# A change to a kernel

A Trainium2 kernel in Tile for eight cores. Each change is traced through the code before it is run; then its result is given, and at the end why.

## The inputs

From the reference program:

~~~python
kernel_name = 'mk_flamingo_gated_d1_seqx_r2_9a1a53'
~~~

The reference program's inputs, by name, type and shape, before any split over the cores:

~~~text
x: bfloat16 [8, 512, 512]
ctx_1024: bfloat16 [8, 512, 512]
g_xattn: bfloat16 [1]
g_ffn: bfloat16 [1]
L0_xattn_w_sim: bfloat16 [1536]
L0_xattn_b_sim: bfloat16 [1]
L0_xattn_W_qv: bfloat16 [2048, 512]
L0_xattn_b_qv: bfloat16 [512]
L0_ffn_Wq: bfloat16 [512, 512]
L0_ffn_Wk: bfloat16 [512, 512]
L0_ffn_Ws: bfloat16 [512, 40]
L0_ffn_Wd: bfloat16 [512, 40]
L0_ffn_Wv: bfloat16 [5, 512, 64]
L0_ffn_Wo: bfloat16 [5, 64, 512]
~~~

## The kernel

This version passes the check below.

~~~python
import concourse.bass as bass
import concourse.tile as tile
from concourse import mybir
from concourse.libnrt import get_dma_mask_from_physical, logical_to_physical_core_id, PhysicalAddress
from concourse.masks import make_identity
BF = mybir.dt.bfloat16
F32 = mybir.dt.float32
ALU = mybir.AluOpType
ACTF = mybir.ActivationFunctionType
AX = mybir.AxisListType
ENG = mybir.EngineType
NT, D, H, E_, DH = 4, 512, 8, 5, 64
SHIFT = 35.0
def input_shard_spec():
    b = ("core_a", "core_b", "hbm")
    return {"x": (b, None, None), "ctx_1024": (b, None, None)}
def kernel(tc, ins, outs):
    nc = tc.nc
    out = outs[0]
    x, ctx = ins["x"], ins["ctx_1024"]
    with (
        tc.sbuf_pool(name="const", bufs=1) as cp,
        tc.sbuf_pool(name="work", bufs=2) as wp,
        tc.sbuf_pool(name="stat", bufs=4) as sp,
        tc.psum_pool(name="pst", bufs=2) as pst,
        tc.psum_pool(name="psa", bufs=2) as psa,
    ):
        x_sb = cp.tile([128, NT, D], BF, name="x_sb")
        c_sb = cp.tile([128, NT, D], BF, name="c_sb")
        x_v = x[0].rearrange("(p n) d -> p n d", n=NT)
        c_v = ctx[0].rearrange("(p n) d -> p n d", n=NT)
        wrow = cp.tile([12, 128], BF, name="wrow")
        bq = cp.tile([1, D], BF, name="bq")
        gg = cp.tile([128, 2], BF, name="gg")
        for t, v in ((x_sb, x_v), (c_sb, c_v)):
            for n in range(0, NT, 2):
                nc.sync.dma_start(t[:, n], v[:, n])
                nc.scalar.dma_start(t[:, n + 1], v[:, n + 1])
        nc.sync.dma_start(wrow[:], ins["L0_xattn_w_sim"].rearrange("(c p) -> c p", p=128))
        nc.sync.dma_start(gg[:, 0:1], ins["g_xattn"].rearrange("(o d) -> o d", o=1).broadcast_to([128, 1]))
        wqv = cp.tile([128, 4, NT, D], BF, name="wqv")
        wqv_src = ins["L0_xattn_W_qv"].rearrange("(a c p) d -> a p c d", a=4, p=128)
        nc.sync.dma_start(wqv[:, 0], wqv_src[0])
        nc.sync.dma_start(bq[:], ins["L0_xattn_b_qv"].rearrange("(o d) -> o d", o=1))
        nc.sync.dma_start(gg[:, 1:2], ins["g_ffn"].rearrange("(o d) -> o d", o=1).broadcast_to([128, 1]))
        for a in (3, 1, 2):
            nc.sync.dma_start(wqv[:, a], wqv_src[a])
        wv = cp.tile([128, NT, 400], BF, name="wv")
        for c in range(NT):
            nc.sync.dma_start(
                wv[:, c, 0:320].rearrange("p (e k) -> p e k", e=E_),
                ins["L0_ffn_Wv"][:, c * 128 : (c + 1) * 128, :].rearrange("e p k -> p e k"),
            )
        nc.sync.dma_start(wv[:, :, 320:360], ins["L0_ffn_Ws"].rearrange("(c p) g -> p c g", p=128))
        nc.sync.dma_start(wv[:, :, 360:400], ins["L0_ffn_Wd"].rearrange("(c p) g -> p c g", p=128))
        wqk = cp.tile([128, 2, NT, D], BF, name="wqk")
        nc.sync.dma_start(wqk[:, 0], ins["L0_ffn_Wq"].rearrange("(c p) d -> p c d", p=128))
        nc.sync.dma_start(wqk[:, 1], ins["L0_ffn_Wk"].rearrange("(c p) d -> p c d", p=128))
        wo = cp.tile([128, 3, D], BF, name="wo")
        wo_src = ins["L0_ffn_Wo"].rearrange("e k d -> (e k) d")
        nc.sync.dma_start(wo[:, 0:2, :], wo_src[0:256].rearrange("(c p) d -> p c d", p=128))
        nc.sync.dma_start(wo[0:64, 2, :], wo_src[256:320])
        warm = cp.tile([128, D], BF, name="warm")
        idf = cp.tile([128, 128], F32, name="idf")
        ident = cp.tile([128, 128], BF, name="ident")
        ones_r = cp.tile([1, 128], F32, name="ones_r")
        ones_b = cp.tile([128, 128], BF, name="ones_b")
        v_sb = cp.tile([128, NT, H, 65], BF, name="v_sb")
        mhalf = cp.tile([128, 1], F32, name="mhalf")
        nshift = cp.tile([128, 1], F32, name="nshift")
        dummy = cp.tile([128, 1], F32, name="dummy")
        wcol = cp.tile([128, 12], F32, name="wcol")
        w1b = cp.tile([128, 4], BF, name="w1b")
        e_sb = cp.tile([128, NT, D], BF, name="e_sb")
        eT = cp.tile([128, NT, D], BF, name="eT")
        cT = cp.tile([128, NT, D], BF, name="cT")
        epT = cp.tile([128, NT, D], BF, name="epT")
        tg = cp.tile([128, 2], F32, name="tg")
        tbq = cp.tile([1, D], BF, name="tbq")
        w1s = cp.tile([128, NT, D], BF, name="w1s")
        w4s = cp.tile([128, NT, D], BF, name="w4s")
        w14 = w4s
        nm = cp.tile([128, NT], F32, name="nm")
        pT = cp.tile([128, NT, NT, 128], BF, name="pT")
        hqT = cT
        ehT = epT
        x2 = cp.tile([128, NT, D], F32, name="x2")
        xnT = cp.tile([128, NT, 4, 128], BF, name="xnT")
        qk = cp.tile([128, NT, 2, 4, 128], BF, name="qk")
        mask_o = cp.tile([128, NT, H, E_, 2], BF, name="mask_o")
        fin = cp.tile([128, NT, D], BF, name="fin")
        stage = cp.tile([128, 7, NT, D], BF, name="stage")
        pTx = cp.tile([128, NT, NT, H, 128], BF, name="pTx")
        def sl(it):
            return slice(it * 128, (it + 1) * 128)
        with tc.manual_schedule(engines={ENG.PE, ENG.Activation, ENG.DVE, ENG.Pool}):
            nc.vector.memset(warm[:], 0)
            make_identity(nc, idf[:])
            nc.vector.memset(mhalf[:], -0.5)
            nc.vector.memset(nshift[:], -SHIFT)
            nc.scalar.activation(dummy[:], mhalf[:], ACTF.Exp)
            nc.vector.memset(ones_r[:], 1.0)
            nc.vector.memset(ones_b[:], 1.0)
            nc.vector.memset(v_sb[:, :, :, 64:65], 1.0)
            nc.vector.tensor_copy(ident[:], idf[:])
            def warmup(n):
                for _ in range(n):
                    nc.tensor.matmul(wm[:], warm[:, 0:128], warm[:])
            wm = psa.tile([128, D], F32, name="wm", tag="a")
            warmup(9)
            def bn(src):
                st = sp.tile([128, 6], F32, name="st")
                nc.vector.bn_stats(st[:], src)
                return st
            def rstd(mv, n):
                rs = sp.tile([128, n], F32, name="rs")
                nc.gpsimd.tensor_scalar(rs[:], mv[:, :, 1], 1e-5, None, ALU.add)
                nc.gpsimd.tensor_tensor(rs[:], rs[:], mhalf[:, 0:1].to_broadcast([128, n]), ALU.pow)
                return rs
            def aggr(st):
                mv = sp.tile([128, 1, 2], F32, name="mv")
                nc.vector.bn_aggr(mv[:, 0], st[:])
                return mv[:, 0], rstd(mv, 1)
            def apply(it, mv, rs):
                n = it % 2
                nc.vector.tensor_scalar(
                    e_sb[:, it, :], x_sb[:, it, :], mv[:, n, 0:1], rs[:, n : n + 1], ALU.subtract, ALU.mult
                )
            mva = sp.tile([128, 2, 2], F32, name="mva")
            mvb = sp.tile([128, 2, 2], F32, name="mvb")
            b0 = bn(x_sb[:, 0, :])
            b1 = bn(x_sb[:, 1, :])
            nc.vector.bn_aggr(mva[:, 0], b0[:])
            b2 = bn(x_sb[:, 2, :])
            nc.vector.bn_aggr(mva[:, 1], b1[:])
            rsa = rstd(mva, 2)
            b3 = bn(x_sb[:, 3, :])
            nc.vector.bn_aggr(mvb[:, 0], b2[:])
            nc.vector.bn_aggr(mvb[:, 1], b3[:])
            rsb = rstd(mvb, 2)
            apply(0, mva, rsa)
            apply(1, mva, rsa)
            apply(2, mvb, rsb)
            apply(3, mvb, rsb)
            with tc.psum_pool(name="psE", bufs=4) as psE:
                wm = psE.tile([128, D], F32, name="wm2", tag="s")
                for it in range(NT):
                    tag, pool = ("t", pst) if it < 2 else ("a", psa)
                    pt = pool.tile([128, 4, 128], BF, name="ptc", tag=tag)
                    for c in range(4):
                        nc.tensor.transpose(pt[:, c, :], c_sb[:, it, c * 128 : (c + 1) * 128], ident[:])
                    nc.scalar.copy(cT[:, :, sl(it)], pt[:])
                    warmup(1)
                warmup(2)
                wps = psE.tile([128, 12], BF, name="wps", tag="s")
                nc.tensor.transpose(wps[:], wrow[:], ident[0:12, 0:12])
                nc.scalar.copy(wcol[:], wps[:])
                nc.scalar.copy(w1b[:], wps[:, 0:4])
                nc.scalar.activation(tg[:, 0:1], gg[:, 0:1], ACTF.Tanh)
                sims = []
                def sim_tile(it, cs):
                    if cs[0] == 0:
                        st_ = psE.tile([128, D], F32, name="sim", tag="s")
                        sims.append(st_)
                    for c in cs:
                        nc.tensor.matmul(sims[it][:], epT[:, c, sl(it)], cT[:, c, :], start=c == 0, stop=c == NT - 1)
                pts = []
                for c in range(NT):
                    tag, pool = ("t", pst) if c < 2 else ("a", psa)
                    pt = pool.tile([128, NT, 128], BF, name="pte", tag=tag)
                    pts.append(pt)
                    for it in range(NT):
                        nc.tensor.transpose(pt[:, it, :], e_sb[:, it, c * 128 : (c + 1) * 128], ident[:])
                    if c % 2 == 0:
                        nc.vector.tensor_scalar(
                            epT[:, c, :], pt[:], wcol[:, 8 + c : 9 + c], wcol[:, 4 + c : 5 + c], ALU.mult, ALU.add
                        )
                    else:
                        nc.scalar.activation(
                            epT[:, c, :], pt[:], ACTF.Identity, scale=wcol[:, 8 + c : 9 + c], bias=wcol[:, 4 + c : 5 + c]
                        )
                for it in range(NT):
                    sim_tile(it, (0,))
                for it in range(NT):
                    sim_tile(it, (1, 2, 3))
                for c in range(2):
                    nc.vector.tensor_copy(eT[:, c, :], pts[c][:])
                    nc.scalar.copy(eT[:, 2 + c, :], pts[2 + c][:])
                for c in range(NT):
                    nc.gpsimd.tensor_scalar(w1s[:, c, :], wqv[:, 0, c, :], tg[:, 0:1], None, ALU.mult)
                nc.gpsimd.tensor_scalar(tbq[:], bq[:], tg[0:1, 0:1], None, ALU.mult)
                e1 = psa.tile([128, NT], F32, name="e1", tag="a")
                for it in range(NT):
                    for c in range(NT):
                        nc.tensor.matmul(
                            e1[:, it : it + 1], eT[:, c, sl(it)], w1b[:, c : c + 1], start=c == 0, stop=c == NT - 1
                        )
                wm = psa.tile([128, D], F32, name="wm", tag="a")
                ps, ss, rcs, dgs = {}, {}, {}, {}
                def mx(it):
                    nc.vector.tensor_reduce(nm[:, it : it + 1], sims[it][:], AX.X, ALU.max, negate=True)
                def ex(it):
                    ps[it] = wp.tile([128, D], BF, name="p", bufs=4)
                    ss[it] = sp.tile([128, 1], F32, name="s")
                    nc.scalar.activation(ps[it][:], sims[it][:], ACTF.Exp, bias=nm[:, it : it + 1], accum_out=ss[it][:])
                def rc(it):
                    rcs[it] = sp.tile([128, 1], F32, name="r")
                    nc.vector.reciprocal(rcs[it][:], ss[it][:])
                def dg(it):
                    dgs[it] = wp.tile([128, 128], BF, name="dg")
                    nc.vector.tensor_scalar(dgs[it][:], ident[:], rcs[it][:], None, ALU.mult)
                def ptr(it):
                    tag, pool = ("t", pst) if it < 2 else ("s", psE)
                    pt = pool.tile([128, 4, 128], F32, name="ptp", tag=tag)
                    for c in range(4):
                        nc.tensor.matmul(pt[:, c, :], ps[it][:, c * 128 : (c + 1) * 128], dgs[it][:])
                    return pt
                for it in range(3):
                    mx(it)
                    ex(it)
                rc(0)
                dg(0)
                mx(3)
                ex(3)
                pt0 = ptr(0)
                warmup(1)
                nc.scalar.copy(pT[:, 0], pt0[:])
                rc(1)
                rc(2)
                dg(1)
                pt1 = ptr(1)
                dg(2)
                pt2 = ptr(2)
                z = cp.tile([128, NT], F32, name="z")
                nc.vector.tensor_tensor(z[:], e1[:], nm[:], ALU.subtract)
                rc(3)
                zm = cp.tile([128, 1], F32, name="zm")
                nc.vector.tensor_reduce(zm[:], z[:], AX.X, ALU.max)
                dg(3)
                zr = psa.tile([1, 128], F32, name="zr", tag="a")
                nc.tensor.matmul(zr[:], zm[:], idf[:])
                nc.vector.tensor_copy(pT[:, 1], pt1[:])
                pt3 = ptr(3)
                nc.scalar.copy(pT[:, 2], pt2[:])
                zx = cp.tile([1, 1], F32, name="zx")
                nc.vector.tensor_reduce(zx[:], zr[:], AX.X, ALU.max, negate=True)
                zb = psa.tile([128, 1], F32, name="zb", tag="a")
                nc.tensor.matmul(zb[:], ones_r[:], zx[:])
                nc.vector.tensor_copy(pT[:, 3], pt3[:])
                nz = cp.tile([128, 1], F32, name="nz")
                nc.vector.tensor_copy(nz[:], zb[:])
                u = cp.tile([128, NT], BF, name="u")
                nc.scalar.activation(u[:], z[:], ACTF.Exp, bias=nz[:])
                def hq_mm(dc, hf):
                    hs = slice(hf * 256, hf * 256 + 256)
                    hq = psE.tile([128, 2, 128], F32, name="hq", tag="s")
                    for jt in range(NT):
                        nc.tensor.matmul(
                            hq[:], c_sb[:, jt, dc * 128 : (dc + 1) * 128], pT[:, 2 * hf : 2 * hf + 2, jt, :],
                            start=jt == 0, stop=jt == NT - 1,
                        )
                    nc.scalar.activation(
                        hqT[:, dc, hs], hq[:].rearrange("p a b -> p (a b)"), ACTF.Identity, scale=tg[:, 0:1]
                    )
                def eh(dc, hf):
                    hs = slice(hf * 256, hf * 256 + 256)
                    nc.vector.tensor_tensor(ehT[:, dc, hs], eT[:, dc, hs], hqT[:, dc, hs], ALU.mult)
                hq_mm(0, 0)
                hq_mm(1, 0)
                hb = psa.tile([128, 5], F32, name="hb", tag="a")
                for it in range(NT):
                    nc.tensor.matmul(hb[:, 4:5], ones_b[:], u[:, it : it + 1], start=it == 0, stop=it == NT - 1)
                for dc in range(NT):
                    for it in range(NT):
                        nc.tensor.matmul(
                            hb[:, dc : dc + 1], e_sb[:, it, dc * 128 : (dc + 1) * 128], u[:, it : it + 1],
                            start=it == 0, stop=it == NT - 1,
                        )
                rt = cp.tile([128, 1], F32, name="rt")
                nc.vector.reciprocal(rt[:], hb[:, 4:5])
                hcb = cp.tile([128, NT], F32, name="hcb")
                nc.vector.tensor_scalar(hcb[:], hb[:, 0:4], rt[:], tg[:, 0:1], ALU.mult, ALU.mult)
                hq_mm(2, 0)
                eh(0, 0)
                eh(1, 0)
                hq_mm(3, 0)
                for c in (2, 3, 0, 1):
                    nc.vector.tensor_scalar(w4s[:, c, :], wqv[:, 3, c, :], hcb[:, c : c + 1], None, ALU.mult)
                    if c >= 2:
                        nc.gpsimd.tensor_tensor(w14[:, c, :], w4s[:, c, :], w1s[:, c, :], ALU.add)
                eh(2, 0)
                eh(3, 0)
                for c in (0, 1):
                    nc.vector.tensor_tensor(w14[:, c, :], w4s[:, c, :], w1s[:, c, :], ALU.add)
                for dc in range(NT):
                    hq_mm(dc, 1)
                    eh(dc, 1)
                nc.scalar.activation(tg[:, 1:2], gg[:, 1:2], ACTF.Tanh)
            with tc.psum_pool(name="pss", bufs=2) as pss:
                hcqs, xns, ths, xvs, gls = {}, {}, {}, {}, {}
                def hcq_mm(it, parts=(0, 1, 2)):
                    for gi in parts:
                        src, w = ((hqT, wqv[:, 1]), (ehT, wqv[:, 2]), (eT, w14))[gi]
                        if gi == 0:
                            hcqs[it] = psa.tile([128, D], F32, name="hcq", tag="a")
                            nc.tensor.matmul(hcqs[it][:], ident[:], x_sb[:, it, :], start=True, stop=False)
                            nc.tensor.matmul(hcqs[it][:], ones_b[0:1, :], tbq[:], start=False, stop=False)
                        for c in range(NT):
                            nc.tensor.matmul(
                                hcqs[it][:], src[:, c, sl(it)], w[:, c, :], start=False, stop=gi == 2 and c == NT - 1
                            )
                lns = {}
                def ln2a(it):
                    mv, rs = aggr(bn(hcqs[it][:]))
                    nb = sp.tile([128, 1], F32, name="nb")
                    nc.vector.tensor_scalar(nb[:], mv[:, 0:1], -1.0, None, ALU.mult)
                    nc.gpsimd.tensor_tensor(nb[:], nb[:], rs[:], ALU.mult)
                    lns[it] = nb, rs
                def ln2b(it):
                    nb, rs = lns[it]
                    xns[it] = xn = wp.tile([128, D], BF, name="xn")
                    nc.scalar.activation(xn[:], hcqs[it][:], ACTF.Identity, bias=nb[:], scale=rs[:])
                def x2c(it):
                    nc.vector.tensor_copy(x2[:, it, :], hcqs[it][:])
                def xn_tr(it):
                    pt = pst.tile([128, 4, 128], BF, name="ptx", tag="t")
                    for c in range(4):
                        nc.tensor.transpose(pt[:, c, :], xns[it][:, c * 128 : (c + 1) * 128], ident[:])
                    nc.scalar.copy(xnT[:, it], pt[:])
                grp = {0: (0, 0, 2), 1: (0, 1, 2), 2: (2, 0, 1), 3: (3, 0, 1)}
                def xv_mm(it):
                    g, n, ng = grp[it]
                    if n == 0:
                        gls[g] = (
                            wp.tile([128, ng, 16, E_], F32, name="gl", tag=f"gl{ng}"),
                            wp.tile([128, ng, 8, E_], F32, name="th", tag=f"th{ng}"),
                        )
                    gl, th = gls[g]
                    pv = pst.tile([128, 400], F32, name="pv", tag="t")
                    for c in range(NT):
                        nc.tensor.matmul(pv[:], xnT[:, it, c, :], wv[:, c, :], start=c == 0, stop=c == NT - 1)
                    xvs[it] = xv = wp.tile([128, 320], BF, name="xv")
                    nc.scalar.copy(xv[:], pv[:, 0:320])
                    nc.scalar.activation(
                        th[:, n], pv[:, 320:360].rearrange("p (g e) -> p g e", e=E_), ACTF.Tanh, scale=0.5
                    )
                    nc.vector.tensor_copy(gl[:, n], pv[:, 320:400].rearrange("p (g e) -> p g e", e=E_))
                wves = {}
                def gates(g):
                    gl, th = gls[g]
                    ng = grp[g][2]
                    m1 = wp.tile([128, ng, 16], F32, name="m1", tag=f"m1{ng}")
                    nc.vector.tensor_reduce(m1[:], gl[:], AX.X, ALU.max)
                    nc.vector.tensor_scalar(th[:], th[:], 0.5, 0.5, ALU.mult, ALU.add)
                    eq = wp.tile([128, ng, 16, E_], F32, name="eq", tag=f"eq{ng}")
                    nc.vector.tensor_tensor(
                        eq[:], gl[:], m1[:].unsqueeze(3).to_broadcast([128, ng, 16, E_]), ALU.is_ge
                    )
                    nc.vector.scalar_tensor_tensor(eq[:], eq[:], -1e30, gl[:], ALU.mult, ALU.add)
                    m2 = wp.tile([128, ng, 16], F32, name="m2", tag=f"m2{ng}")
                    nc.vector.tensor_reduce(m2[:], eq[:], AX.X, ALU.max)
                    mk = wp.tile([128, ng, 8, E_], F32, name="mk", tag=f"mk{ng}")
                    nc.vector.tensor_tensor(
                        mk[:], gl[:, :, 0:8, :], m2[:, :, 0:8].unsqueeze(3).to_broadcast([128, ng, 8, E_]), ALU.is_ge
                    )
                    nc.vector.tensor_tensor(mk[:], mk[:], th[:], ALU.mult)
                    for n in range(ng):
                        nc.vector.tensor_tensor(
                            mask_o[:, g + n],
                            gl[:, n, 8:16, :].unsqueeze(3).to_broadcast([128, 8, E_, 2]),
                            m2[:, n, 8:16].unsqueeze(2).unsqueeze(3).to_broadcast([128, 8, E_, 2]),
                            ALU.is_ge,
                        )
                    wves[g] = wve = wp.tile([128, 8 * ng, E_, 2], BF, name="wve", tag=f"wve{ng}")
                    nc.vector.tensor_copy(
                        wve[:],
                        mk[:].rearrange("p t h e -> p (t h) e").unsqueeze(3).to_broadcast([128, 8 * ng, E_, 2]),
                    )
                def vmul(it):
                    xv, wve = xvs[it], wves[grp[it][0]]
                    h0 = grp[it][1] * 8
                    pr = wp.tile([128, E_, 8, DH], BF, name="pr")
                    for e in (4, 0, 1, 2, 3):
                        (nc.gpsimd if e == 4 else nc.vector).tensor_tensor(
                            pr[:, e].rearrange("p h (a b) -> p h a b", b=2),
                            xv[:, e * 64 : (e + 1) * 64].rearrange("p (a b) -> p a b", b=2).unsqueeze(1).to_broadcast([128, 8, 32, 2]),
                            wve[:, h0 : h0 + 8, e, :].unsqueeze(2).to_broadcast([128, 8, 32, 2]),
                            ALU.mult,
                        )
                    nc.vector.tensor_tensor(pr[:, 0:2], pr[:, 0:2], pr[:, 2:4], ALU.add)
                    nc.vector.tensor_tensor(pr[:, 0], pr[:, 0], pr[:, 1], ALU.add)
                    (nc.vector if it == 3 else nc.gpsimd).tensor_tensor(
                        v_sb[:, it, :, 0:64], pr[:, 0], pr[:, 4], ALU.add
                    )
                def qk_mm(it, a, eng):
                    pq = pst.tile([128, 4, 128], F32, name="pq", tag="t")
                    for hp in range(4):
                        for c in range(NT):
                            nc.tensor.matmul(
                                pq[:, hp, :], wqk[:, a, c, hp * 128 : (hp + 1) * 128], xnT[:, it, c, :],
                                start=c == 0, stop=c == NT - 1,
                            )
                    if eng is nc.scalar:
                        nc.scalar.copy(qk[:, it, a], pq[:])
                    else:
                        eng.tensor_copy(qk[:, it, a], pq[:])
                pTv = pTx[:].rearrange("p i j (hp par) n -> p i j par hp n", par=2)
                def score(it, jt):
                    sc = pss.tile([128, 2, 4, 128], F32, name="sc", tag="sc")
                    for hp in range(4):
                        for par in range(2):
                            ps_ = slice(par * 64, par * 64 + 64)
                            nc.tensor.matmul(sc[:, par, hp, :], qk[ps_, jt, 1, hp, :], qk[ps_, it, 0, hp, :])
                    nc.scalar.activation(pTv[:, it, jt], sc[:], ACTF.Exp, bias=nshift[:], scale=0.125)
                ats, cts = {}, {}
                def pvmul(it, a):
                    if a == 0:
                        ats[it] = (
                            wp.tile([128, H, DH], BF, name="an"),
                            wp.tile([128, H, E_, 2], BF, name="mo"),
                            wp.tile([128, H, E_, DH], BF, name="po"),
                        )
                    an, mo, po = ats[it]
                    h0 = 4 * a
                    av = psa.tile([128, 4, 65], F32, name="av", tag="a")
                    for h in range(4):
                        for jt in range(NT):
                            nc.tensor.matmul(
                                av[:, h, :], pTx[:, it, jt, h0 + h, :], v_sb[:, jt, h0 + h, :],
                                start=jt == 0, stop=jt == NT - 1,
                            )
                    rs = sp.tile([128, 4, 1], F32, name="rs2")
                    nc.vector.reciprocal(rs[:], av[:, :, 64:65])
                    nc.scalar.copy(an[:, h0 : h0 + 4, :], av[:, :, 0:64])
                    nc.gpsimd.tensor_tensor(
                        mo[:, h0 : h0 + 4], mask_o[:, it, h0 : h0 + 4],
                        rs[:].unsqueeze(2).to_broadcast([128, 4, E_, 2]), ALU.mult,
                    )
                def pomul(it, a):
                    an, mo, po = ats[it]
                    h0 = 4 * a
                    for e in (4, 0, 1, 2, 3):
                        (nc.gpsimd if e == 4 else nc.vector).tensor_tensor(
                            po[:, h0 : h0 + 4, e, :].rearrange("p h (a b) -> p h a b", b=2),
                            an[:, h0 : h0 + 4, :].rearrange("p h (a b) -> p h a b", b=2),
                            mo[:, h0 : h0 + 4, e, :].unsqueeze(2).to_broadcast([128, 4, 32, 2]),
                            ALU.mult,
                        )
                    if it < 3:
                        for eng, es in ((nc.gpsimd, slice(4, 5)), (nc.vector, slice(0, 4))):
                            eng.tensor_tensor(
                                po[:, h0 : h0 + 2, es], po[:, h0 : h0 + 2, es], po[:, h0 + 2 : h0 + 4, es], ALU.add
                            )
                def outA(it):
                    an, mo, po = ats[it]
                    pf = po[:].rearrange("p h e k -> p h (e k)")
                    hl = list(range(8)) if it == 3 else [0, 1, 4, 5]
                    pt = pst.tile([128, 3, 128], F32, name="pct", tag="t")
                    ct = wp.tile([128, 3, 128], BF, name="ct")
                    for ch in range(3):
                        w = 64 if ch == 2 else 128
                        for n, h in enumerate(hl):
                            nc.tensor.matmul(
                                pt[0:w, ch, :], pf[:, h, ch * 128 : ch * 128 + w], ident[:],
                                start=n == 0, stop=n == len(hl) - 1,
                            )
                    nc.scalar.copy(ct[:, 0:2, :], pt[:, 0:2, :])
                    nc.scalar.copy(ct[0:64, 2, :], pt[0:64, 2, :])
                    cts[it] = ct
                def outB(it):
                    ct = cts[it]
                    nh = 2 if it == 3 else 1
                    w = D // nh
                    for n in range(nh):
                        cs = slice(n * w, (n + 1) * w)
                        fo = pst.tile([128, w], F32, name="fo", tag="t")
                        nc.tensor.matmul(fo[:], ct[:, 0, :], wo[:, 0, cs], start=True, stop=False)
                        nc.tensor.matmul(fo[:], ct[:, 1, :], wo[:, 1, cs], start=False, stop=False)
                        nc.tensor.matmul(fo[:], ct[0:64, 2, :], wo[0:64, 2, cs], start=False, stop=True)
                        nc.vector.scalar_tensor_tensor(
                            fin[:, it, cs], fo[:], tg[:, 1:2], x2[:, it, cs], ALU.mult, ALU.add
                        )
                A, V = nc.scalar, nc.vector
                hcq_mm(0)
                ln2a(0)
                x2c(0)
                ln2b(0)
                hcq_mm(1)
                ln2a(1)
                x2c(1)
                xn_tr(0)
                ln2b(1)
                hcq_mm(2)
                ln2a(2)
                x2c(2)
                xn_tr(1)
                xv_mm(0)
                xv_mm(1)
                gates(0)
                qk_mm(0, 0, A)
                ln2b(2)
                qk_mm(0, 1, A)
                vmul(0)
                qk_mm(1, 0, A)
                qk_mm(1, 1, A)
                xn_tr(2)
                score(0, 0)
                score(0, 1)
                hcq_mm(3, (0,))
                vmul(1)
                score(1, 0)
                hcq_mm(3, (1,))
                score(1, 1)
                hcq_mm(3, (2,))
                ln2a(3)
                xv_mm(2)
                gates(2)
                x2c(3)
                qk_mm(2, 0, A)
                ln2b(3)
                qk_mm(2, 1, A)
                vmul(2)
                xn_tr(3)
                score(2, 0)
                xv_mm(3)
                gates(3)
                score(0, 2)
                qk_mm(3, 0, A)
                vmul(3)
                score(1, 2)
                qk_mm(3, 1, A)
                score(0, 3)
                score(1, 3)
                score(2, 1)
                pvmul(0, 0)
                pvmul(0, 1)
                pomul(0, 0)
                pomul(0, 1)
                score(2, 2)
                pvmul(1, 0)
                pvmul(1, 1)
                score(2, 3)
                pomul(1, 0)
                outA(0)
                pomul(1, 1)
                score(3, 0)
                outB(0)
                pvmul(2, 0)
                pvmul(2, 1)
                score(3, 1)
                outA(1)
                pomul(2, 0)
                score(3, 2)
                outB(1)
                pomul(2, 1)
                score(3, 3)
                outA(2)
                pvmul(3, 0)
                pvmul(3, 1)
                outB(2)
                pomul(3, 0)
                pomul(3, 1)
                outA(3)
                outB(3)
        pieces = [(0, 0, D), (1, 0, D), (2, 0, D), (3, 0, 256), (3, 256, D)]
        with tc.collective(replica_groups=[list(range(8))], shared_outs=[stage[:]], sems=len(pieces)) as cc:
            o_v = out.rearrange("r (p n) d -> p r n d", n=NT)
            for n, (it, c0, c1) in enumerate(pieces):
                for arm in tc.SwitchCoreId([ENG.Pool, ENG.SP], n=256):
                    r = arm.logical % 8
                    base = arm.logical - r
                    dst = PhysicalAddress.from_phys(
                        logical_to_physical_core_id(base, arm.node_id_4), node_id=arm.node_id_4
                    )
                    if r:
                        cc.remote_dma(
                            stage[:, r - 1, it, c0:c1], fin[:, it, c0:c1], remote_sem=cc.sems[n], pid=dst.pnc,
                            routing_id=dst.rid, dma_engine_mask=get_dma_mask_from_physical(arm.pa.phys, dst.phys),
                        )
                    else:
                        tot = 0
                        for k in range(1, 8):
                            ph = logical_to_physical_core_id(base + k, arm.node_id_4)
                            tot += bin(get_dma_mask_from_physical(ph, dst.phys)).count("1")
                        if n == 0:
                            cc.wait_entry_barrier(synchronizes=[stage[:]])
                        cc.wait_inc(cc.sems[n], tot, acquire=[stage[:, :, it, c0:c1]])
                        nc.sync.dma_start(o_v[:, 0, it, c0:c1], fin[:, it, c0:c1])
                        nc.sync.dma_start(o_v[:, 1:8, it, c0:c1], stage[:, :, it, c0:c1])
~~~

## The check

Each version is built for the chip and then run in the instruction-level simulator with its race detector on. The run must end, and the outputs must be finite and agree with the reference within bounds. A version can fail by a data race, a semaphore race, a deadlock, NaN or inf, wrong values, a read of memory that it has not written, or a refusal by the build. The simulator fills memory that was never written with NaN and refuses most reads of bytes that still belong to an earlier tile. Tile gives a tile its slot at its first write; tiles of one tag take their slots in the order in which the code first writes them, while other ready work may be reordered; a deadlock over slots is found when the kernel is built.

## Change 1, to the kernel above

~~~diff
--- before.py
+++ after.py
@@ -11,6 +11,8 @@
 ENG = mybir.EngineType
 NT, D, H, E_, DH = 4, 512, 8, 5, 64
 SHIFT = 35.0
+R_LO, R_HI = 4e-31, 1e26
+N_OK = 32 * 128
 def input_shard_spec():
     b = ("core_a", "core_b", "hbm")
     return {"x": (b, None, None), "ctx_1024": (b, None, None)}
@@ -25,12 +27,14 @@
         tc.psum_pool(name="pst", bufs=2) as pst,
         tc.psum_pool(name="psa", bufs=2) as psa,
     ):
-        x_sb = cp.tile([128, NT, D], BF, name="x_sb")
-        c_sb = cp.tile([128, NT, D], BF, name="c_sb")
+        early = tc.sbuf_pool(name="early", bufs=1)
+        ep = early.__enter__()
+        x_sb = ep.tile([128, NT, D], BF, name="x_sb")
+        c_sb = ep.tile([128, NT, D], BF, name="c_sb")
         x_v = x[0].rearrange("(p n) d -> p n d", n=NT)
         c_v = ctx[0].rearrange("(p n) d -> p n d", n=NT)
-        wrow = cp.tile([12, 128], BF, name="wrow")
-        bq = cp.tile([1, D], BF, name="bq")
+        wrow = ep.tile([12, 128], BF, name="wrow")
+        bq = ep.tile([1, D], BF, name="bq")
         gg = cp.tile([128, 2], BF, name="gg")
         for t, v in ((x_sb, x_v), (c_sb, c_v)):
             for n in range(0, NT, 2):
@@ -38,7 +42,7 @@
                 nc.scalar.dma_start(t[:, n + 1], v[:, n + 1])
         nc.sync.dma_start(wrow[:], ins["L0_xattn_w_sim"].rearrange("(c p) -> c p", p=128))
         nc.sync.dma_start(gg[:, 0:1], ins["g_xattn"].rearrange("(o d) -> o d", o=1).broadcast_to([128, 1]))
-        wqv = cp.tile([128, 4, NT, D], BF, name="wqv")
+        wqv = ep.tile([128, 4, NT, D], BF, name="wqv")
         wqv_src = ins["L0_xattn_W_qv"].rearrange("(a c p) d -> a p c d", a=4, p=128)
         nc.sync.dma_start(wqv[:, 0], wqv_src[0])
         nc.sync.dma_start(bq[:], ins["L0_xattn_b_qv"].rearrange("(o d) -> o d", o=1))
@@ -71,17 +75,17 @@
         dummy = cp.tile([128, 1], F32, name="dummy")
         wcol = cp.tile([128, 12], F32, name="wcol")
         w1b = cp.tile([128, 4], BF, name="w1b")
-        e_sb = cp.tile([128, NT, D], BF, name="e_sb")
-        eT = cp.tile([128, NT, D], BF, name="eT")
-        cT = cp.tile([128, NT, D], BF, name="cT")
-        epT = cp.tile([128, NT, D], BF, name="epT")
+        e_sb = ep.tile([128, NT, D], BF, name="e_sb")
+        eT = ep.tile([128, NT, D], BF, name="eT")
+        cT = ep.tile([128, NT, D], BF, name="cT")
+        epT = ep.tile([128, NT, D], BF, name="epT")
         tg = cp.tile([128, 2], F32, name="tg")
-        tbq = cp.tile([1, D], BF, name="tbq")
-        w1s = cp.tile([128, NT, D], BF, name="w1s")
-        w4s = cp.tile([128, NT, D], BF, name="w4s")
+        tbq = ep.tile([1, D], BF, name="tbq")
+        w1s = ep.tile([128, NT, D], BF, name="w1s")
+        w4s = ep.tile([128, NT, D], BF, name="w4s")
         w14 = w4s
         nm = cp.tile([128, NT], F32, name="nm")
-        pT = cp.tile([128, NT, NT, 128], BF, name="pT")
+        pT = ep.tile([128, NT, NT, 128], BF, name="pT")
         hqT = cT
         ehT = epT
         x2 = cp.tile([128, NT, D], F32, name="x2")
@@ -89,7 +93,8 @@
         qk = cp.tile([128, NT, 2, 4, 128], BF, name="qk")
         mask_o = cp.tile([128, NT, H, E_, 2], BF, name="mask_o")
         fin = cp.tile([128, NT, D], BF, name="fin")
-        stage = cp.tile([128, 7, NT, D], BF, name="stage")
+        rsall = cp.tile([128, NT, H], F32, name="rsall")
+        flag = cp.tile([1, 2], mybir.dt.int32, name="flag")
         pTx = cp.tile([128, NT, NT, H, 128], BF, name="pTx")
         def sl(it):
             return slice(it * 128, (it + 1) * 128)
@@ -413,12 +418,13 @@
                             nc.tensor.matmul(sc[:, par, hp, :], qk[ps_, jt, 1, hp, :], qk[ps_, it, 0, hp, :])
                     nc.scalar.activation(pTv[:, it, jt], sc[:], ACTF.Exp, bias=nshift[:], scale=0.125)
                 ats, cts = {}, {}
-                def pvmul(it, a):
+                def pvmul(it, a, gp=nc.gpsimd):
                     if a == 0:
+                        tp, sfx = (wp, "") if gp is nc.gpsimd else (lp, "f")
                         ats[it] = (
-                            wp.tile([128, H, DH], BF, name="an"),
-                            wp.tile([128, H, E_, 2], BF, name="mo"),
-                            wp.tile([128, H, E_, DH], BF, name="po"),
+                            tp.tile([128, H, DH], BF, name="an" + sfx),
+                            tp.tile([128, H, E_, 2], BF, name="mo" + sfx),
+                            tp.tile([128, H, E_, DH], BF, name="po" + sfx),
                         )
                     an, mo, po = ats[it]
                     h0 = 4 * a
@@ -429,34 +435,34 @@
                                 av[:, h, :], pTx[:, it, jt, h0 + h, :], v_sb[:, jt, h0 + h, :],
                                 start=jt == 0, stop=jt == NT - 1,
                             )
-                    rs = sp.tile([128, 4, 1], F32, name="rs2")
-                    nc.vector.reciprocal(rs[:], av[:, :, 64:65])
+                    rs = rsall[:, it, h0 : h0 + 4].unsqueeze(2)
+                    nc.vector.reciprocal(rs, av[:, :, 64:65])
                     nc.scalar.copy(an[:, h0 : h0 + 4, :], av[:, :, 0:64])
-                    nc.gpsimd.tensor_tensor(
+                    gp.tensor_tensor(
                         mo[:, h0 : h0 + 4], mask_o[:, it, h0 : h0 + 4],
-                        rs[:].unsqueeze(2).to_broadcast([128, 4, E_, 2]), ALU.mult,
-                    )
-                def pomul(it, a):
+                        rs.unsqueeze(2).to_broadcast([128, 4, E_, 2]), ALU.mult,
+                    )
+                def pomul(it, a, gp=nc.gpsimd):
                     an, mo, po = ats[it]
                     h0 = 4 * a
                     for e in (4, 0, 1, 2, 3):
-                        (nc.gpsimd if e == 4 else nc.vector).tensor_tensor(
+                        (gp if e == 4 else nc.vector).tensor_tensor(
                             po[:, h0 : h0 + 4, e, :].rearrange("p h (a b) -> p h a b", b=2),
                             an[:, h0 : h0 + 4, :].rearrange("p h (a b) -> p h a b", b=2),
                             mo[:, h0 : h0 + 4, e, :].unsqueeze(2).to_broadcast([128, 4, 32, 2]),
                             ALU.mult,
                         )
                     if it < 3:
-                        for eng, es in ((nc.gpsimd, slice(4, 5)), (nc.vector, slice(0, 4))):
+                        for eng, es in ((gp, slice(4, 5)), (nc.vector, slice(0, 4))):
                             eng.tensor_tensor(
                                 po[:, h0 : h0 + 2, es], po[:, h0 : h0 + 2, es], po[:, h0 + 2 : h0 + 4, es], ALU.add
                             )
-                def outA(it):
+                def outA(it, tp=wp):
                     an, mo, po = ats[it]
                     pf = po[:].rearrange("p h e k -> p h (e k)")
                     hl = list(range(8)) if it == 3 else [0, 1, 4, 5]
                     pt = pst.tile([128, 3, 128], F32, name="pct", tag="t")
-                    ct = wp.tile([128, 3, 128], BF, name="ct")
+                    ct = tp.tile([128, 3, 128], BF, name="ct")
                     for ch in range(3):
                         w = 64 if ch == 2 else 128
                         for n, h in enumerate(hl):
@@ -480,7 +486,68 @@
                         nc.vector.scalar_tensor_tensor(
                             fin[:, it, cs], fo[:], tg[:, 1:2], x2[:, it, cs], ALU.mult, ALU.add
                         )
-                A, V = nc.scalar, nc.vector
+                def check(pr_):
+                    okt = sp.tile([128, 2, 2 * H], BF, name="okt")
+                    rv = rsall[:, 2 * pr_ : 2 * pr_ + 2, :].rearrange("p t h -> p (t h)")
+                    nc.gpsimd.tensor_scalar(okt[:, 0], rv, R_LO, None, ALU.is_gt)
+                    nc.gpsimd.tensor_scalar(okt[:, 1], rv, R_HI, None, ALU.is_lt)
+                    cnt = pst.tile([1, 4 * H], F32, name="cnt", tag="t")
+                    nc.tensor.matmul(cnt[:], ones_b[:, 0:1], okt[:].rearrange("p a b -> p (a b)"))
+                    with nc.allow_low_precision("exact small integer count"):
+                        nc.vector.tensor_reduce(flag[:, pr_ : pr_ + 1], cnt[:], AX.X, ALU.add)
+                def exact(it):
+                    for h in range(H):
+                        hp, ps_ = h // 2, slice((h % 2) * 64, (h % 2) * 64 + 64)
+                        sn = pst.tile([128, NT, 128], F32, name="sn", tag="t")
+                        nc.tensor.matmul(sn[:], qk[ps_, it, 0, hp, :], qk[ps_, :, 1, hp, :])
+                        snv = sn[:].rearrange("p a b -> p (a b)")
+                        nmx = lp.tile([128, 1], F32, name="nmx")
+                        nc.vector.tensor_reduce(nmx[:], snv, AX.X, ALU.max, negate=True)
+                        nc.vector.tensor_scalar(nmx[:], nmx[:], 0.125, None, ALU.mult)
+                        p = lp.tile([128, D], BF, name="pf")
+                        nc.scalar.activation(p[:], snv, ACTF.Exp, bias=nmx[:], scale=0.125)
+                        pt = pst.tile([128, 4, 128], BF, name="ptf", tag="t")
+                        for c in range(4):
+                            nc.tensor.transpose(pt[:, c, :], p[:, c * 128 : (c + 1) * 128], ident[:])
+                        nc.scalar.copy(pTx[:, it, :, h, :], pt[:])
+                    for a_ in range(2):
+                        pvmul(it, a_, nc.vector)
+                        pomul(it, a_, nc.vector)
+                    outA(it, lp)
+                    outB(it)
+                def guard(pr_):
+                    n_ok = nc.values_load(
+                        flag[0:1, pr_ : pr_ + 1], engines=[ENG.PE, ENG.Activation, ENG.DVE], min_val=0, max_val=4096 * H
+                    )
+                    with tc.If(n_ok < N_OK, preferred_fallthrough_block=False):
+                        exact(2 * pr_)
+                        exact(2 * pr_ + 1)
+                def send(n):
+                    it, c0, c1 = pieces[n]
+                    for arm in tc.SwitchCoreId([ENG.Pool, ENG.SP], n=256):
+                        r = arm.logical % 8
+                        base = arm.logical - r
+                        dst = PhysicalAddress.from_phys(
+                            logical_to_physical_core_id(base, arm.node_id_4), node_id=arm.node_id_4
+                        )
+                        if r:
+                            cc.remote_dma(
+                                stage[:, r - 1, it, c0:c1], fin[:, it, c0:c1], remote_sem=cc.sems[n], pid=dst.pnc,
+                                routing_id=dst.rid, dma_engine_mask=get_dma_mask_from_physical(arm.pa.phys, dst.phys),
+                            )
+                        else:
+                            tot = 0
+                            for k in range(1, 8):
+                                ph = logical_to_physical_core_id(base + k, arm.node_id_4)
+                                tot += bin(get_dma_mask_from_physical(ph, dst.phys)).count("1")
+                            if n == 0:
+                                cc.wait_entry_barrier(synchronizes=[stage[:]])
+                            cc.wait_inc(cc.sems[n], tot, acquire=[stage[:, :, it, c0:c1]])
+                            nc.sync.dma_start(o_v[:, 0, it, c0:c1], fin[:, it, c0:c1])
+                            nc.sync.dma_start(o_v[:, 1:8, it, c0:c1], stage[:, :, it, c0:c1])
+                pieces = [(0, 0, D), (1, 0, D), (2, 0, D), (3, 0, 256), (3, 256, D)]
+                o_v = out.rearrange("r (p n) d -> p r n d", n=NT)
+                A = nc.scalar
                 hcq_mm(0)
                 ln2a(0)
                 x2c(0)
@@ -515,15 +582,21 @@
                 ln2a(3)
                 xv_mm(2)
                 gates(2)
-                x2c(3)
                 qk_mm(2, 0, A)
                 ln2b(3)
+                x2c(3)
                 qk_mm(2, 1, A)
                 vmul(2)
                 xn_tr(3)
                 score(2, 0)
                 xv_mm(3)
                 gates(3)
+                early.__exit__(None, None, None)
+                late = tc.sbuf_pool(name="late", bufs=1)
+                lp = late.__enter__()
+                stage = lp.tile([128, 7, NT, D], BF, name="stage")
+                cch = tc.collective(replica_groups=[list(range(8))], shared_outs=[stage[:]], sems=len(pieces))
+                cc = cch.__enter__()
                 score(0, 2)
                 qk_mm(3, 0, A)
                 vmul(3)
@@ -534,56 +607,42 @@
                 score(2, 1)
                 pvmul(0, 0)
                 pvmul(0, 1)
+                score(2, 2)
                 pomul(0, 0)
                 pomul(0, 1)
-                score(2, 2)
                 pvmul(1, 0)
                 pvmul(1, 1)
+                check(0)
                 score(2, 3)
                 pomul(1, 0)
+                score(3, 0)
                 outA(0)
                 pomul(1, 1)
-                score(3, 0)
+                score(3, 1)
                 outB(0)
                 pvmul(2, 0)
                 pvmul(2, 1)
-                score(3, 1)
                 outA(1)
                 pomul(2, 0)
                 score(3, 2)
                 outB(1)
+                guard(0)
+                send(0)
+                send(1)
                 pomul(2, 1)
                 score(3, 3)
-                outA(2)
                 pvmul(3, 0)
                 pvmul(3, 1)
+                check(1)
+                outA(2)
                 outB(2)
                 pomul(3, 0)
                 pomul(3, 1)
                 outA(3)
                 outB(3)
-        pieces = [(0, 0, D), (1, 0, D), (2, 0, D), (3, 0, 256), (3, 256, D)]
-        with tc.collective(replica_groups=[list(range(8))], shared_outs=[stage[:]], sems=len(pieces)) as cc:
-            o_v = out.rearrange("r (p n) d -> p r n d", n=NT)
-            for n, (it, c0, c1) in enumerate(pieces):
-                for arm in tc.SwitchCoreId([ENG.Pool, ENG.SP], n=256):
-                    r = arm.logical % 8
-                    base = arm.logical - r
-                    dst = PhysicalAddress.from_phys(
-                        logical_to_physical_core_id(base, arm.node_id_4), node_id=arm.node_id_4
-                    )
-                    if r:
-                        cc.remote_dma(
-                            stage[:, r - 1, it, c0:c1], fin[:, it, c0:c1], remote_sem=cc.sems[n], pid=dst.pnc,
-                            routing_id=dst.rid, dma_engine_mask=get_dma_mask_from_physical(arm.pa.phys, dst.phys),
-                        )
-                    else:
-                        tot = 0
-                        for k in range(1, 8):
-                            ph = logical_to_physical_core_id(base + k, arm.node_id_4)
-                            tot += bin(get_dma_mask_from_physical(ph, dst.phys)).count("1")
-                        if n == 0:
-                            cc.wait_entry_barrier(synchronizes=[stage[:]])
-                        cc.wait_inc(cc.sems[n], tot, acquire=[stage[:, :, it, c0:c1]])
-                        nc.sync.dma_start(o_v[:, 0, it, c0:c1], fin[:, it, c0:c1])
-                        nc.sync.dma_start(o_v[:, 1:8, it, c0:c1], stage[:, :, it, c0:c1])
+                guard(1)
+                send(2)
+                send(3)
+                send(4)
+                cch.__exit__(None, None, None)
+                late.__exit__(None, None, None)
~~~

### Trace

1. The hunks, in the diff's order.
   - Constants `R_LO, R_HI` and `N_OK = 32 * 128`.
   - A new SBUF pool `early` takes x_sb, c_sb, wrow, bq, wqv, e_sb, eT, cT, epT, tbq, w1s, w4s and pT from `cp`.
   - `stage` leaves `cp`; `rsall` [128,4,8] F32 and `flag` [1,2] int32 join it.
   - `pvmul`, `pomul` and `outA` take an engine or a pool; `rs` becomes a view of `rsall`.
   - New functions `check`, `exact`, `guard` and `send`; `cnt`, `sn` and `ptf` use pst tag "t".
   - `x2c(3)` moves behind `ln2b(3)`. `early` exits after `gates(3)`; `late`, `stage` and the collective open there.
   - Scores, `outA` and the sends are reordered; the tail block moves inside the schedule.

2. SBUF space. `early` per partition: x_sb, c_sb, e_sb, eT, cT, epT, w1s, w4s and pT at 4096 each make 36864; wqv is 16384; bq and tbq are 2048 and wrow 256, about 55.5 KB. `late`: stage 28672, anf 1024, mof 160, pof 5120, pf 1024, ct 768 and nmx padded, under 38 KB. `late` follows `early`, so the peak drops by about 28 KB against the passing version. Space closes.

3. Is anything in `early` read after the exit? Last readers: `hcq_mm(3, (2,))` reads eT and w14 (that is w4s); part 0 reads x_sb, tbq, hqT (cT) and wqv[:,1]; part 1 reads ehT (epT) and wqv[:,2]. All are issued before `gates(3)`. Later code reads xnT, qk, wqk, wo, tg, x2, ident and ones_b, all in `cp`. No late reader remains.

4. Can a peer write `stage` while core 0 still reads `early`? `stage` takes bytes that `early` held, and seven peers write into it. The collective is entered after the exit and after `stage` is made, with `shared_outs=[stage[:]]`, so the entry signal belongs to that tile, and Tile tracks the release of older tiles in those bytes. Core 0 also executes `cc.wait_entry_barrier(synchronizes=[stage[:]])` before its first `wait_inc`. How the entry signal is tied to the release is not printed; the printed order puts it behind every last reader. This is the riskiest access.

5. `check(0)`: `rv` is rsall[:, 0:2, :] as [128,16]. `okt` [128,2,16] is filled in both halves by GpSimd, SBUF to SBUF, so no PSUM operand reaches that engine. The matmul has lhsT [128,1] and rhs [128,32], out [1,32] = `4 * H`. All good gives 32 columns of 128, sum 4096 = `N_OK`. The reduce writes flag[:,0:1], exact below 2^24, inside `allow_low_precision`. `max_val` is 32768. `rsall` for it 0 and 1 was written by the four preceding `pvmul` calls; `check(1)` follows `pvmul(3, 1)`. Every byte is written first.

6. View shapes: `rsall[:, it, h0 : h0 + 4].unsqueeze(2)` is [128,4,1], matching `av[:, :, 64:65]`; another unsqueeze gives [128,4,1,1], broadcast to [128,4,5,2]. Same as the old tile, without rotation of slots.

7. Does the fallback compute the same layout? For h=5, hp=2 and partitions 64-127. `sn` has lhsT q [64,128] and rhs k [64,4,128]: 128 queries by 512 keys, one 2 KiB bank. The row maximum is negated and scaled by 0.125, then Exp with scale 0.125. Four transposes put keys on partitions, and `pTx[:, it, :, h, :]` receives [128,4,128], the (jt, query) order that `pvmul` reads; h = 2*hp + par agrees with `pTv`. Normalisation comes from column 64 of v_sb as before. Values are right on either branch.

8. Engines in the `If`: PE, Activation and DVE load n_ok. Inside, `pvmul` and `pomul` get `nc.vector`, so no Pool instruction lies in the branch and no DMA either. The DVE operands mask_o, mof, anf and pof all start at partition 0, so the two-quadrant hazard of the Trainium skill's VectorE page does not arise.

9. Slots around the branch. Is an outer tile of tag "t" or "a" still open across `guard(0)`? Before it, both `pvmul(2, *)` have had their av read, and `outB(1)` has read its fo. Tags in `exact` rotate over two pst slots with readers in order; `lp` tiles have one slot each, reused in order. Main an/mo/po in `wp`: it=2 needs it=0 freed, and `outA(0)` precedes `pvmul(2, 0)`; it=3 needs `outA(1)`, which precedes `pvmul(3, 0)`. No cycle over slots.

10. Cross-engine order at `check(0)`: Pool does the mo multiply, then okt; PE waits okt for cnt; DVE's reduce waits for cnt before `pomul(1, 0)`. Pool's earlier work, `pomul(0, 1)`, needs only an and mo, already issued ahead on ACT and Pool. Scores (3,0) and (3,1) wait on the two sc slots, freed by exps in ACT order. PSUM stands at pst 2, psa 2, sc 2×2 = 8 banks.

11. Can `send(0)` on core 0 hang Pool before `pomul(2, 1)`? Its `wait_inc` awaits seven peers' piece 0. A peer sends after its own guard(0), needing the entry signal, issued at collective entry, earlier in the program. Peers never await core 0's later pieces. Semaphores stay one per piece with the same `tot`, so there is no shared count between pieces.

12. Does the fallback rewrite `fin` behind a send? `guard(0)` precedes sends 0 and 1 and covers it 0 and 1; `guard(1)` covers 2 and 3 and precedes sends 2 to 4. The sends read `fin` after both possible writers, a dependency Tile tracks. `x2c(3)` after `ln2b(3)` only adds a second reader of the same hcq bank, with Tile's bank tracking between engines.

13. Weighing. No certain fault appears. The remaining risks are the reused bytes under `stage` and the builder's acceptance of closing `early` inside the `pss` block (a different memory space). The riskiest access, the peers' writes into `stage`, is held by the collective being entered after `early.__exit__(None, None, None)` with `stage` as its shared output. The forecast is a pass.

Verdict before the run: it passes the check (chance of passing: 70 in 100).

### Result

The version passed the check.

## Why change 1 passed

A near version deadlocked:

~~~text
concourse.bass_interp.DeadlockException: Deadlock detected!
Tile an_1380 (needed by I-1275, BassTileConditionalBlock from kernel.py::520) is waiting for a slot of tag 'an' (without tag= or offset=, a tile's tag is its name) of pool 'work' (bufs=2); only 1 of that tag's slots is held (by an_1182), but this control-flow block can't start until as many are free as its body uses.
If the tiles on a line above must be live at the same time, raise bufs= for their tag or give some of them another tag.
Core 0, ins I-1640, BassTileSwitchBlock from kernel.py::525 deadlocked waiting for instruction I-1457, InstTensorScalarPtr from kernel.py::484 to complete in instruction I-1640
[cut]
~~~

From that version to this one (the hunks that bear on the fault; 9 others are left out):

~~~diff
--- before.py
+++ after.py
@@ -420,8 +421,9 @@
                 def pvmul(it, a, gp=nc.gpsimd):
                     if a == 0:
+                        tp, sfx = (wp, "") if gp is nc.gpsimd else (lp, "f")
                         ats[it] = (
-                            wp.tile([128, H, DH], BF, name="an"),
-                            wp.tile([128, H, E_, 2], BF, name="mo"),
-                            wp.tile([128, H, E_, DH], BF, name="po"),
+                            tp.tile([128, H, DH], BF, name="an" + sfx),
+                            tp.tile([128, H, E_, 2], BF, name="mo" + sfx),
+                            tp.tile([128, H, E_, DH], BF, name="po" + sfx),
                         )
                     an, mo, po = ats[it]
@@ -592,4 +592,10 @@
                 xv_mm(3)
                 gates(3)
+                early.__exit__(None, None, None)
+                late = tc.sbuf_pool(name="late", bufs=1)
+                lp = late.__enter__()
+                stage = lp.tile([128, 7, NT, D], BF, name="stage")
+                cch = tc.collective(replica_groups=[list(range(8))], shared_outs=[stage[:]], sems=len(pieces))
+                cc = cch.__enter__()
                 score(0, 2)
                 qk_mm(3, 0, A)
~~~

The place that could most easily break is `guard(0)`, which stands between `pvmul(2, 0)` and the later `pomul(2, 1)` and `outA(2)`. The `an` tile of it=2 is therefore live across the conditional block. The body runs `exact` twice, and each run makes an an/mo/po set.

In the near version those sets came from `work`, tag 'an', bufs=2. The message states the rule: the block "can't start until as many are free as its body uses". The body uses two slots and one was held by an_1182, by the code's order likely it=2's tile. The last reader of that `an` tile is `pomul(2, 1)` (`outA(2)` reads only `po`), which this version's order issues behind the block. Neither side moves. The switch block I-1640 waiting for I-1457 is likely the send of `fin` waiting for the `outB` write inside the `If`.

This version keeps it right with `tp, sfx = (wp, "") if gp is nc.gpsimd else (lp, "f")`. The fallback then uses `anf`, `mof` and `pof` in `late`, tags that no tile outside the two blocks uses, so all their slots are free when the block starts. Closing `early` before `late` opens lets `late`, with `stage` in it, reuse early's bytes, after the last readers in `hcq_mm(3, (2,))`.

On a chip. No chip run of this version is shown, and a pass in the simulator leaves that open.

The trace in hindsight. Step 9 came nearest: it has the `lp` tiles reused in order and no cycle, but it asks only about tags "t" and "a" across the branch. It never says that it=2's `an` is held there, nor that the fallback's own tags answer it.

Step 11: "Its `wait_inc` awaits seven peers' piece 0" is false. As called here, `cc.wait_inc` declares the count and holds no engine; the later `nc.sync.dma_start` that reads `stage` waits.

Step 12: "only adds a second reader" is false. `x2c(3)` already read that tile, as did `bn`; the change moves it behind `ln2b(3)`.

Step 4 rested on an unprinted tie between the entry signal and the release. The pass settles that for the simulator only, and closing `early` inside `pss` for the build.

To carry over. When a conditional block is added under a `manual_schedule` and makes tiles of tags also used outside it, count which slots of each tag are held across the block by tiles whose last access stands after it; as the message puts it, the block "can't start until as many are free as its body uses", and a tag whose slots are all free, like `anf` here, does not hold it back.
